# A change to a kernel

A Trainium2 kernel in raw Bass. Each change is traced through the code before it is run; then its result is given, and at the end why.

## The inputs

The reference program's inputs, by name, type and shape:

~~~text
x: float32 [3125, 128]
src: int32 [103125]
dst: int32 [103125]
L0_gnn_Wl1: float32 [128, 128]
L0_gnn_bl1: float32 [128]
L0_gnn_Wr1: float32 [128, 128]
L0_gnn_Wl2: float32 [128, 128]
L0_gnn_bl2: float32 [128]
L0_gnn_Wr2: float32 [128, 128]
L1_gnn_W_self: float32 [128, 128]
L1_gnn_b_self: float32 [128]
L1_gnn_W_neigh: float32 [128, 128]
L1_gnn_b_neigh: float32 [128]
L2_gnn_W_neigh1: float32 [128, 128]
L2_gnn_W_self1: float32 [128, 128]
L2_gnn_b_self1: float32 [128]
L2_gnn_W_neigh2: float32 [128, 128]
L2_gnn_W_self2: float32 [128, 128]
L2_gnn_b_self2: float32 [128]
L2_gnn_W_neigh3: float32 [128, 128]
L2_gnn_W_self3: float32 [128, 128]
L2_gnn_b_self3: float32 [128]
L3_gnn_Wq: float32 [128, 128]
L3_gnn_bq: float32 [128]
L3_gnn_Wk: float32 [128, 128]
L3_gnn_bk: float32 [128]
L3_gnn_Wv: float32 [128, 128]
L3_gnn_bv: float32 [128]
L3_gnn_Wo: float32 [128, 128]
L3_gnn_bo: float32 [128]
L3_gnn_gamma1: float32 [128]
L3_gnn_beta1: float32 [128]
L3_gnn_gamma2: float32 [128]
L3_gnn_beta2: float32 [128]
~~~

## The kernel

This version passes the check below. Parts that the changes do not touch are left out, as marked.

~~~python
from contextlib import ExitStack
import concourse.bass as bass
from concourse import mybir
F32 = mybir.dt.float32
BF16 = mybir.dt.bfloat16
I32 = mybir.dt.int32
ALU = mybir.AluOpType
ACT = mybir.ActivationFunctionType
AX = mybir.AxisListType
ENG = mybir.EngineType
P = 128
N = 3125
E = 103125
D = 128
# ... lines 15 to 41 left out
AHEAD = 4
# ... lines 43 to 51 left out
LAG = {0: (0, 1, 0, 2), 1: (0, 1, 0, 3), 2: (1, 2, 3, 3), 3: (1, 2, 0, 2), 4: (0, 0, 0, 1), 5: (0, 0, 0, 1), 6: (0, 1, 0, 1)}
# ... lines 53 to 70 left out
    def slot(self, n=2):
        return self.c % n
    def count(self, engine, sem, held=None):
# ... lines 74 to 77 left out
    def landed(self, engine, sems, held=None):
# ... lines 79 to 86 left out
        self.engine, self.sem, self.steps, self.turned = engine, sem, 0, 0
# ... lines 88 to 95 left out
    def step(self, ins):
        self.start(ins)
        self.settle()
# ... lines 99 to 108 left out
        before = chain.steps
# ... lines 110 to 118 left out
        before = chain.steps
# ... lines 120 to 183 left out
def phase(nc, stack, tag="", clear=False):
    handles = []
    def sb(name, shape, dt=F32):
        return stack.enter_context(nc.sbuf_tensor(name + tag, shape, dt))
    def ps(name, n):
        return [stack.enter_context(nc.psum_tensor(f"{name}{i}{tag}", [P, 512], F32)) for i in range(n)]
    def sem(name):
        if not clear:
            return stack.enter_context(nc.semaphore(name + tag))
# ... lines 193 to 199 left out
    return sb, ps, sem
def build_counts(nc, t, v, counts):
# ... lines 202 to 204 left out
    with ExitStack() as ctx:
        sb, ps, sem = phase(nc, ctx, "_build", clear=True)
# ... lines 207 to 223 left out
        share = ps("share", 2 * GB)
# ... lines 225 to 252 left out
        consts, start_ready, keys_ready = sem("consts"), sem("start_ready"), sem("keys_ready")
# ... lines 254 to 265 left out
        def _(sp):
# ... lines 267 to 289 left out
        def _(pool):
# ... lines 291 to 295 left out
            nc.gpsimd.memset(one[:, :], 1.0).then_inc(consts, 1)
# ... lines 297 to 314 left out
            def either_over():
                chain.step(nc.gpsimd.tensor_tensor(col_over, col_over, pair_over[:, :], ALU.add))
            def edges_over():
                chain.step(nc.gpsimd.tensor_tensor(col_over, col_over, is_edge, ALU.mult))
            def any_fails():
                pool.wait_ge(flat_tested, 1)
                nc.gpsimd.tensor_tensor(test[:, 0, :], test[:, 0, :], col_over, ALU.add).then_inc(all_tested, 1)
# ... lines 322 to 337 left out
        def _(dve):
# ... lines 339 to 361 left out
            dve.wait_ge(consts, 1)
# ... lines 363 to 370 left out
            chain.step(nc.vector.scalar_tensor_tensor(key[:, :], src_tile[:, :], float(WP), pair_rel[:, :], ALU.mult, ALU.add))
            chain.step(nc.vector.tensor_copy(low_b, low[:, :]))
            nc.vector.tensor_scalar(key_b, key[:, :], float(-MID), None, ALU.add).then_inc(keys_ready, 1)
# ... lines 374 to 396 left out
            def turn(k, last=False, flag=False):
                for j in range(UB // GB):
# ... lines 399 to 403 left out
                    _, first = nc.values_load_multi_w_load_instructions(
                        pair_starts[:, :, bass.ds(k * (UB // 2) + j * (GB // 2), GB // 2), 0], engines=(ENG.DVE,), min_val=0,
                        max_val=NA - WP, skip_runtime_bounds_check_because="bounded above by the min, below by the node numbers")
                    for i in range(GB):
# ... lines 408 to 411 left out
                        nc.vector.tensor_tensor(window, share[GB * j + i][:, 0:KW].rearrange("p (t w) -> p t w", w=WP), window,
                                                ALU.add).then_inc(column_sums, 1)
# ... lines 414 to 427 left out
        def _(act):
            act.wait_ge(zero_ready, 1)
            nc.scalar.activation(zeros_act, zero[:, :].to_broadcast([P, ends[3] - ends[2]]), ACT.Copy).then_inc(act_zeroed, 1)
            act.wait_ge(consts, 1)
# ... lines 432 to 449 left out
            def step(g):
                two_squares(g + 1)
                one_hot(g)
                other_squares(g + 1)
# ... lines 454 to 463 left out
        def _(pe):
# ... lines 465 to 485 left out
def dense_layers(nc, t, v, counts, by_edge=False):
    RING = 4
    with ExitStack() as ctx:
        sb, ps, sem = phase(nc, ctx, "_by_edge" if by_edge else "", clear=by_edge)
# ... lines 490 to 514 left out
        z_bank, t_bank, d_bank = ps("z_bank", AHEAD), ps("t_bank", 2), ps("d_bank", 2)
# ... lines 516 to 520 left out
        consts = sem("pass_consts")
# ... lines 522 to 617 left out
                def step(dt):
                    first = dt.k is None and dt.c == 0
                    if not (p == 0 and dt.k is None and dt.c < 2):
                        load_next(p, dt)
                    if p and first:
                        sp.wait_ge(d_done, NT * p)
                        sp.wait_ge(s_ready, NT * p)
                        if p < 6:
                            load_weights(p + 1)
                    stage(lambda d: store_x(p, d), dt, LAG[p][0] + 1)
                    stage(lambda d: store_h(p, d), dt, LAG[p][1] + 1)
                    stage(lambda d: store(p, d), dt, min(LAG[p][3] + 2, PEELED - 1))
                    stage(lambda d: store_queries(p, d), dt, PEELED - 1)
# ... lines 631 to 637 left out
        def pool_passes(pool, passes):
            chain = pool_chain
            if 0 in passes:
# ... lines 641 to 643 left out
                nc.gpsimd.memset(inv_root[:, :], -0.5).then_inc(consts, 1)
                pool.wait_ge(consts, 1)
# ... lines 646 to 659 left out
            def deviation(p, dt):
                n = nth(ALL, p, dt)
                if p in X_IN:
                    k = nth(X_IN, p, dt)
                    (k + 1).count(pool, var_ready, held)
                    chain.step(nc.gpsimd.tensor_scalar(col(n, VE), col(n, MV.start + 1), EPS_LN, None, ALU.add))
# ... lines 666 to 671 left out
            def self_term(p, dt):
# ... lines 673 to 677 left out
                nc.gpsimd.tensor_tensor(s_out[:, n.slot(), 0:D], ys[:, n.slot(), D:2 * D], bias[p % 2][:, 0:D],
                                        ALU.add).then_inc(s_ready, 1)
            for p in passes:
                if p:
                    weights_landed(pool, p)
                if p == 2:
                    nc.gpsimd.tensor_tensor(bias[0][:, 0:D], bias[0][:, 0:D], bias[0][:, D:2 * D], ALU.add).then_inc(bias_summed, 1)
                    pool.wait_ge(bias_summed, 1)
                def step(dt):
                    new_x, norm, _, last = LAG[p]
                    if p < 6:
                        stage(lambda d: self_term(p, d), dt, last + 1)
                    stage(lambda d: h_norm(p, d), dt, norm)
                    stage(lambda d: deviation(p, d), dt, new_x)
                    stage(lambda d: sum_norm(p, d), dt, 0)
                over_tiles(chain, step, LAG[p][3] + 1)
        def tensor_passes(pe, passes):
            chain = pe_chain
            pe.wait_ge(consts, 1)
            def transpose(p, dt):
# ... lines 698 to 700 left out
                nc.tensor.transpose(t_bank[n.slot()][:, 0:P], h[:, n.slot(), :], v.ident[:, :]).then_inc(t_done, 1)
# ... lines 702 to 730 left out
            begun_sources = [[0] * AHEAD for _ in range(PASSES + 1)]
# ... lines 732 to 787 left out
                def step(dt):
                    if p and (dt.k is not None or dt.c < NT):
                        neighbour_sum(p, dt)
                        return
                    filling = dt.k is None and NT <= dt.c and 0 < p < 6 and not by_edge
                    if filling and dt.c == NT:
                        begin(p + 1, FILL[p][0])
                    stage(lambda d: transpose(p, d), dt, TURNED[p])
                    if filling:
                        begin(p + 1, FILL[p][1])
                    stage(lambda d: products(p, d), dt, TURNED[p])
                    if filling:
                        begin(p + 1, FILL[p][2])
                    if p == 0 and not by_edge:
                        stage(source_for_first_tiles, dt, PEELED - 1)
# ... lines 803 to 805 left out
        def scalar_passes(act, passes):
            chain = act_chain
            act.wait_ge(consts, 1)
# ... lines 809 to 812 left out
            def turned(p, dt):
# ... lines 814 to 816 left out
                nc.scalar.activation(hT[:, n.slot(), :], t_bank[n.slot()][:, 0:P], ACT.Copy).then_inc(hT_ready, 1)
# ... lines 818 to 886 left out
                def step(dt):
                    new_x, norm, log, last = LAG[p]
                    if p in (0, 1, 6):
                        stage(lambda d: turned(p, d), dt, TURNED[p])
                    stage(lambda d: log_map(p, d), dt, log)
                    if norm:
                        stage(lambda d: next_h(p, d), dt, norm)
                    stage(lambda d: tanh(p, d), dt, new_x)
                    if p not in (0, 1, 6):
                        stage(lambda d: turned(p, d), dt, TURNED[p])
                    stage(lambda d: second(p, d), dt, last)
                    stage(lambda d: sum_squares(p, d), dt, 0)
                    stage(lambda d: logs(p, d), dt, norm)
                    if p == 6:
                        stage(lambda d: query_part(p, d), dt, last + 2)
                    if not norm:
                        stage(lambda d: next_h(p, d), dt, norm)
                over_tiles(chain, step, LAG[p][3] + 2 * (p == 6))
        def vector_passes(dve, passes):
# ... lines 906 to 908 left out
            def new_out(p, dt):
                n = nth(ALL, p, dt)
                this = out[:, n.slot(), :]
                if p:
# ... lines 913 to 920 left out
                    nc.vector.tensor_reduce(z_sum[:, :], z[:, 0:YW].rearrange("p (k d) -> p d k", k=PARTS), AX.X,
                                            ALU.add).then_inc(z_read, 1)
# ... lines 923 to 926 left out
                    nc.vector.scalar_tensor_tensor(this, z_sum[:, :], inv_now, s_in[:, k.slot(), :], ALU.mult,
                                                   ALU.add).then_inc(out_ready, 1)
            def new_x(p, dt):
# ... lines 930 to 935 left out
                if p:
# ... lines 937 to 947 left out
                    if p == 6:
                        nc.vector.tensor_tensor(x_now, this, x_now, ALU.add).then_inc(x_ready, 1)
                    else:
                        nc.vector.scalar_tensor_tensor(x_now, this, col(n, FAC), x_now, ALU.mult, ALU.add).then_inc(x_ready, 1)
# ... lines 952 to 990 left out
            def biased(p, dt):
# ... lines 992 to 996 left out
                chain.step(nc.vector.tensor_tensor(qkv[:, dt.slot(), 0:2 * D], d_bank[n.slot()][:, 0:2 * D], bias[p % 2][:, :], ALU.add))
                nc.vector.tensor_tensor(qkv[:, dt.slot(), 2 * D:3 * D], d_bank[n.slot()][:, 2 * D:3 * D], bq, ALU.add).then_inc(qkv_ready, 1)
# ... lines 999 to 1024 left out
                def step(dt):
                    if p == 0:
                        input_step(dt)
                        return
                    x, norm, log, last = LAG[p]
                    stage(lambda d: log_factor(p, d), dt, log)
                    if norm > x:
                        stage(lambda d: norm_bias(p, d), dt, norm)
                    if x:
                        stage(lambda d: new_x(p, d), dt, x)
                    stage(lambda d: new_out(p, d), dt, 0)
                    stage(lambda d: log_argument(p, d), dt, norm)
                    if not x:
                        stage(lambda d: new_x(p, d), dt, x)
                    stage(lambda d: second(p, d), dt, last + 1 + 2 * (p == 6))
                    if p == 6:
                        stage(lambda d: biased(p, d), dt, last + 1)
                over_tiles(chain, step, LAG[p][3] + 1 + 2 * (p == 6))
        def run(passes):
            with nc.Block() as block:
                block.sync(lambda sp: sync_passes(sp, passes))
                block.gpsimd(lambda pool: pool_passes(pool, passes))
                block.tensor(lambda pe: tensor_passes(pe, passes))
                block.scalar(lambda act: scalar_passes(act, passes))
                block.vector(lambda dve: vector_passes(dve, passes))
        if not by_edge:
            run(ALL)
            return
        for p in ALL:
            if p:
                sum_by_edge(nc, t, v, counts, z_bank[0], y3[(p - 1) % 2], f"_{p}")
            run((p,))
def attention(nc, t, v, counts):
    RG = GS
    LEAD_OF_GATHERS = 3
# ... lines 1060 to 1065 stand in the diff
    with ExitStack() as ctx:
        room = Room(counts)
        sb, ps, sem = phase(nc, ctx)
        rows_kv = room.take("rows_kv", [P, RG, GC, 2 * D])
        rel_wide = room.take("rel_wide", [P, 2, GE], BF16)
        node_of_edge = room.take("spread", [P, 2, GE], BF16)
        pick = room.take("pick", [P, MR, GC, P])
        msg = room.take("msg", [P, MR, GC, TW])
        prod = room.take("prod", [P, WIDE])
        queries = room.take("queries", [P, 2, QN, D], BF16)
        shift = room.take("shift", [P, 2, P])
        total = room.take("total", [P, 2, TW])
        h_in, x_in = room.take("h_in", [P, 2, D]), room.take("x_in", [P, 2, D])
        h1, h2 = room.take("h1", [P, D]), room.take("h2", [P, 2, D])
        n2, n2T = room.take("n2", [P, D]), room.take("n2T", [P, D])
        out_sum, res = room.take("out_sum", [P, D]), room.take("res", [P, 2, D])
        src_cols = sb("a_src", [P, NC], I32)
        rel_cols = sb("a_rel", [P, NC])
        index = sb("a_index", [P, RG, GC], I32)
        score, clipped = sb("a_score", [P, 2, GC * H]), sb("a_clipped", [P, 2, GC * H])
        first_wide = sb("a_first", [P, LEAD + NG + 4], I32)
# ... lines 1087 to 1092 stand in the diff
        eps, inv_root = sb("a_eps", [P, 1]), sb("a_inv_root", [P, 1])
        query_lane, over = sb("a_query_lane", [P, 1]), sb("a_over", [P, 1])
        apart, one = sb("a_apart", [P, 2, GC * P], BF16), sb("a_one", [P, 1])
        wo = sb("a_wo", [P, D])
        gamma1, beta1 = sb("a_gamma1", [P, D]), sb("a_beta1", [P, D])
# ... lines 1098 to 1104 stand in the diff
        gathered = [sem(f"a_gathered{i}") for i in range(RG)]
        consts, lane_ready = sem("a_consts"), sem("a_lane")
        index_ready, spread_ready, shift_ready = sem("a_index"), sem("a_spread"), sem("a_shift")
        q_done, prod_done, sum_done, clip_done, exp_done = (sem(f"a_{n}") for n in ("q_done", "prod", "sum", "clip", "exp"))
        pick_done, msg_done, agg_done, acc_done, total_ready = (sem(f"a_{n}") for n in ("pick", "msg", "agg", "acc", "total"))
        h1_ready, var1, rstd1, var2, rstd2 = (sem(f"a_{n}") for n in ("h1", "var1", "rstd1", "var2", "rstd2"))
        n2_ready, t_done, n2T_ready, c_done, res_ready = (sem(f"a_{n}") for n in ("n2", "t_done", "n2T", "c_done", "res"))
        dve_steps, act_steps, pool_steps = sem("a_dve"), sem("a_act"), sem("a_pool")
        held = sem("a_held")
        block = ctx.enter_context(nc.Block())
        def steps_from(i, k=None):
            return Num(i, k, PAIR), Num(i // GS, k, 2), i % GS
        def sub(s):
            return s.k is not None or 0 <= s.c < NS
        def group(g):
            return g.k is not None or 0 <= g.c < NG
        def by_power(g):
            return g.k is None and g.c >= NG - 2
        def over_steps(step, chain=None, per_turn=0):
            for i in range(PAIR):
                step(*steps_from(i))
            def turn(k):
                for i in range(PAIR):
                    step(*steps_from(PAIR + i, k))
            turns = NG // 2 - 2
            if chain is None:
                return turn, turns
# ... lines 1132 to 1136 left out
        def _(sp):
# ... lines 1138 to 1140 left out
            def bases(pair, k=None):
                at = pair * 2 if k is None else k * 2 + pair * 2
                _, regs = nc.values_load_multi_w_load_instructions(
# ... lines 1144 to 1146 left out
                _, query_regs = nc.values_load_multi_w_load_instructions(
# ... lines 1148 to 1189 left out
            _, first_bases = nc.values_load_multi_w_load_instructions(
                v.query_bases[0:1, 0:QN], engines=(ENG.SP,), min_val=0, max_val=QLAST,
                skip_runtime_bounds_check_because="bounded above by the min, below by the node numbers")
            load_queries(Num(0), first_bases)
            sp.dma_start(wo[:, :], t["L3_gnn_Wo"]).then_inc(w_ld, 16)
            sp.dma_start(bo[:, :], t["L3_gnn_bo"].rearrange("(a n) -> a n", a=1)).then_inc(w_ld, 16)
            sp.dma_start(gamma1[:, :], t["L3_gnn_gamma1"].partition_broadcast(P)).then_inc(w_ld, 16)
            sp.dma_start(beta1[:, :], t["L3_gnn_beta1"].partition_broadcast(P)).then_inc(w_ld, 16)
            sp.dma_start(gamma2[:, :], t["L3_gnn_gamma2"].rearrange("(p a) -> p a", a=1)).then_inc(w_ld, 16)
            sp.dma_start(beta2[:, :], t["L3_gnn_beta2"].rearrange("(p a) -> p a", a=1)).then_inc(w_ld, 16)
            for i in range(2):
                turn(Num(i), regs, i)
            with sp.Fori(0, NG // 2 - 2) as k:
                regs = bases(1, k)
                for i in range(2):
                    turn(Num(2 + i, k, 2), regs, i)
            for p in range(NG // 2 - 1, NG // 2 + 1):
                regs = bases(p)
                for i in range(2):
                    turn(Num(2 * p + i), regs, i)
            sp.wait_ge(out_st, NG * 16 + 16)
        @block.gpsimd
        def _(pool):
            nc.gpsimd.iota(iota[:, :].bitcast(I32), [[1, P]], base=0, channel_multiplier=0).then_inc(consts, 1)
            pool.wait_ge(consts, 1)
            nc.gpsimd.tensor_copy(iota[:, :], iota[:, :].bitcast(I32)).then_inc(consts, 1)
            nc.gpsimd.memset(total[:, 1, :], 0.0).then_inc(consts, 1)
            nc.gpsimd.memset(ones_row[:, :], 1.0).then_inc(consts, 1)
            nc.gpsimd.memset(eps[:, :], EPS_LN).then_inc(consts, 1)
# ... lines 1219 to 1224 stand in the diff
                    (s - (RG - 1)).count(pool, msg_done, held)
                    (s - (LEAD_OF_GATHERS - 1)).count(pool, prod_done, held)
                    preloaded = s.k is None and s.c < RG - 1
                    for c in range(GC):
                        column = v.first_index[:, s.c * GC + c:s.c * GC + c + 1] if preloaded else index[:, j, c:c + 1]
                        nc.gpsimd.indirect_dma_start(rows_kv[:, j, c, :], None, v.kv,
                                                     bass.IndirectOffsetOnAxis(column, 0)).then_inc(gathered[j], 16)
            turn, turns = over_steps(step)
            with pool.Fori(0, turns) as k:
                turn(k)
            tail(step)
            chain = Chain(pool, pool_steps)
            chain.step(nc.gpsimd.memset(inv_root[:, :], -0.5))
            for g in range(NG - 2, NG):
                for i, (var, ready) in enumerate(((var1, rstd1), (var2, rstd2))):
                    pool.wait_ge(var, g + 1)
                    chain.step(nc.gpsimd.tensor_scalar(stat[:, i, LOG:LOG + 1], stat[:, i, MV.start + 1:MV.stop], EPS_LN, None, ALU.add))
                    nc.gpsimd.tensor_tensor(stat[:, i, RSTD:RSTD + 1], stat[:, i, LOG:LOG + 1], inv_root[:, :],
                                            ALU.pow).then_inc(ready, 1)
        @block.scalar
        def _(act):
            chain = Chain(act, act_steps)
            act.wait_ge(src_ld, 16)
            def stage_index(s, j):
                nc.scalar.activation(index[:, j, :], src_cols[:, bass.ds(s.value(GC), GC)], ACT.Copy).then_inc(index_ready, 1)
            act.wait_ge(consts, 6)
            def square(s, g, j):
# ... lines 1252 to 1268 left out
            def step(s, g, j):
                if group(g + 1):
                    squared = square(s + GS, g + 1, j)
                if sub(s):
                    (s + 1).count(act, clip_done)
                    (s - (MR - 1)).count(act, agg_done)
                    nc.scalar.activation(msg[:, s.slot(MR), :, D:TW], clipped[:, s.slot(), :].rearrange("p (c h) -> p c h", c=GC),
                                         ACT.Exp).then_inc(exp_done, 1)
                if sub(s + (RG - 1)):
                    stage_index(s + (RG - 1), (j - 1) % RG)
                if group(g + 1):
                    one_hot(s + GS, g + 1, j, squared)
                g1, g2 = g - 1, g - 2
                ending = g.k is None and g.c == NG
                if j == (0 if ending else 2) and group(g1):
                    (g1 + 1).count(act, acc_done)
                    (g1 - 1).count(act, h1_ready)
                    nc.scalar.activation(total[:, g1.slot(), :], acc_bank[g1.slot()][:, 0:TW], ACT.Copy).then_inc(total_ready, 1)
                if j == 0 and group(g2):
                    (g2 + 1).count(act, t_done)
                    g2.count(act, c_done)
                    nc.scalar.activation(n2T[:, :], t_bank[:, 0:P], ACT.Identity, bias=beta2[:, :], scale=gamma2[:, :]).then_inc(n2T_ready, 1)
                if j == 3 and group(g1) and not by_power(g1):
                    rstd(g1, 0, var1, rstd1)
                if j == 4 and group(g1) and not by_power(g1):
                    rstd(g1, 1, var2, rstd2)
            over_steps(step, chain, 4 + PAIR)
# ... lines 1296 to 1302 stand in the diff
                    (s + 1).count(pe, spread_ready)
                    if j == 0:
                        pe.wait_ge(q_ld[g.slot()], (g.c // 2 + 1) * 16 * QN * PARTS if g.k is None else
                                   g.k * (16 * QN * PARTS) + (g.c // 2 + 1) * 16 * QN * PARTS)
                    (s - (QB - 1)).count(pe, prod_done)
                    for c in range(GC):
                        ins = nc.tensor.matmul(q_bank[s.slot(QB)][:, c * P:c * P + P],
                                               node_of_edge[0:PARTS * QW, g.slot(), (j * GC + c) * P:(j * GC + c) * P + P],
                                               queries[0:PARTS * QW, g.slot(), j * QN // GS, :], start=True, stop=True)
                    ins.then_inc(q_done, 1)
            def step(s, g, j):
                spread(s + QUERIES_AHEAD, g + (j + QUERIES_AHEAD) // GS, (j + QUERIES_AHEAD) % GS)
                s2 = s - 2
                if sub(s2):
                    ga = g if j >= 2 else g - 1
                    if j == 2:
                        (ga - 1).count(pe, total_ready)
                    (s2 + 1).count(pe, msg_done)
                    (s2 + 1).count(pe, pick_done)
                    (s2 + 1).count(pe, exp_done)
                    for c in range(GC):
                        ins = nc.tensor.matmul(acc_bank[ga.slot()][:, 0:TW], pick[:, s2.slot(MR), c, :], msg[:, s2.slot(MR), c, :],
                                               start=j == 2 and c == 0, stop=False)
                    ins.then_inc(agg_done, 1)
                g1, g2 = g - 1, g - 2
                ending = g.k is None and g.c == NG
                if j == (0 if ending else 1) and group(g1):
                    (g1 + 1).count(pe, shift_ready)
                    g1.count(pe, total_ready)
                    nc.tensor.matmul(acc_bank[g1.slot()][:, 0:TW], shift[:, g1.slot(), :], total[:, (g1 - 1).slot(), :],
                                     start=False, stop=True).then_inc(acc_done, 1)
                if j == 0 and group(g2):
                    (g2 + 1).count(pe, n2_ready)
                    g2.count(pe, n2T_ready)
                    nc.tensor.transpose(t_bank[:, 0:P], n2[:, :], v.ident[:, :]).then_inc(t_done, 1)
# ... lines 1338 to 1345 stand in the diff
            with pe.Fori(0, turns) as k:
                turn(k)
            tail(step)
        @block.vector
        def _(dve):
            chain = Chain(dve, dve_steps)
            dve.wait_ge(cols_ld, 32)
            dve.wait_ge(consts, 8)
            chain.step(nc.vector.tensor_copy(query_lane[:, :], v.lane[:, :]))
            for n in range(1, PARTS):
                chain.step(nc.vector.tensor_scalar(over[:, :], v.lane[:, :], float(n * QW), float(-QW), ALU.is_ge, ALU.mult))
                chain.step(nc.vector.tensor_tensor(query_lane[:, :], query_lane[:, :], over[:, :], ALU.add))
            chain.settle()
            dve.sem_inc(lane_ready, 1)
            chain.step(nc.vector.tensor_scalar(based[:, :], first_wide[:, :], float(LASTBASE), None, ALU.min))
            chain.step(nc.vector.tensor_tensor(shift_col[:, :], based[:, LEAD - 1:LEAD - 1 + NG], based[:, LEAD:LEAD + NG], ALU.subtract))
            chain.step(nc.vector.tensor_scalar(shift_col[:, :], shift_col[:, :], v.lane[:, :], None, ALU.add))
            def shift_nodes(g):
                (g - 1).count(dve, acc_done)
                nc.vector.tensor_tensor(shift[:, g.slot(), :], iota[:, :],
                                        shift_col[:, bass.ds(g.value(), 1)].to_broadcast([P, P]), ALU.is_equal).then_inc(shift_ready, 1)
            def attended(g):
                tot = total[:, g.slot(), :]
                (g + 1).count(dve, total_ready)
                chain.step(nc.vector.tensor_tensor(den[:, 0, :], tot[:, D:TW], thousandth[:, :].to_broadcast([P, H]), ALU.add))
                chain.step(nc.vector.reciprocal(den[:, 1, :], den[:, 0, :]))
                chain.step(nc.vector.tensor_tensor(h1[:, :].rearrange("p (h d) -> p h d", h=H), tot[:, 0:D].rearrange("p (h d) -> p h d", h=H),
                                                   den[:, 1, :].unsqueeze(2).to_broadcast([P, H, DH]), ALU.mult))
                g.landed(dve, h_ld)
                nc.vector.tensor_tensor(h1[:, :], h1[:, :], h_in[:, g.slot(), :], ALU.add).then_inc(h1_ready, 1)
# ... lines 1376 to 1378 left out
                nc.vector.bn_aggr(stat[:, 0, MV], stat[:, 0, BN]).then_inc(var1, 1)
            def normed(y, x, i):
                return nc.vector.scalar_tensor_tensor(y, x, stat[:, i, MV.start:MV.start + 1],
                                                      stat[:, i, RSTD:RSTD + 1].to_broadcast([P, D]), ALU.subtract, ALU.mult)
            def refine(i):
                var, root = stat[:, i, MV.start + 1:MV.stop], stat[:, i, RSTD:RSTD + 1]
                step_ = stat[:, i, LOG:LOG + 1]
                chain.step(nc.vector.scalar_tensor_tensor(step_, var, EPS_LN, root, ALU.add, ALU.mult))
                chain.step(nc.vector.scalar_tensor_tensor(step_, step_, -0.5, root, ALU.mult, ALU.mult))
                chain.step(nc.vector.scalar_tensor_tensor(root, step_, 1.5, root, ALU.add, ALU.mult))
            def first_norm(g):
                h2_now = h2[:, g.slot(), :]
                (g + 1).count(dve, rstd1)
                if not by_power(g):
                    refine(0)
                chain.step(normed(h2_now, h1[:, :], 0))
                chain.step(nc.vector.tensor_tensor(h2_now, h2_now, gamma1[:, :], ALU.mult))
                chain.step(nc.vector.tensor_tensor(h2_now, h2_now, beta1[:, :], ALU.add))
                chain.step(nc.vector.bn_stats(stat[:, 1, BN], h2_now))
                dve.sem_inc(held, 1)
                nc.vector.bn_aggr(stat[:, 1, MV], stat[:, 1, BN]).then_inc(var2, 1)
            def second_norm(g):
                (g + 1).count(dve, rstd2)
                if not by_power(g):
                    refine(1)
                g.count(dve, t_done)
# ... lines 1405 to 1411 stand in the diff
            dve.wait_ge(w_ld, 96)
            dve.wait_ge(consts, 5)
            def step(s, g, j):
                s1 = s - 1
                if sub(s):
                    turn = (s.c // RG + 1) * 16 * GC
                    dve.wait_ge(gathered[j], turn if s.k is None else s.k * (PAIR // RG * 16 * GC) + turn)
                    (s + 1).count(dve, q_done)
                    nc.vector.tensor_tensor(prod[:, :].rearrange("p (c d) -> p c d", c=GC), q_bank[s.slot(QB)][:, :].rearrange("p (c d) -> p c d", c=GC),
                                            rows_kv[:, j, :, 0:D], ALU.mult).then_inc(prod_done, 1)
                    (s - (MR - 1)).count(dve, agg_done)
                    nc.vector.tensor_tensor(pick[:, s.slot(MR), :, :], rel_cols[:, bass.ds(s.value(GC), GC)].unsqueeze(2).to_broadcast([P, GC, P]),
                                            iota[:, :].unsqueeze(1).to_broadcast([P, GC, P]), ALU.is_equal).then_inc(pick_done, 1)
                    (s + 1).count(dve, prod_done)
                    nc.vector.tensor_reduce(score[:, s.slot(), :], prod[:, :].rearrange("p (n d) -> p n d", d=DH), AX.X,
                                            ALU.add).then_inc(sum_done, 1)
                if sub(s1):
                    (s1 + 1).count(dve, exp_done)
                    wide = msg[:, s1.slot(MR), :, :]
                    nc.vector.tensor_tensor(wide[:, :, 0:D].rearrange("p c (h d) -> p c h d", h=H),
                                            rows_kv[:, (j - 1) % RG, :, D:2 * D].rearrange("p c (h d) -> p c h d", h=H),
                                            wide[:, :, D:TW].unsqueeze(3).to_broadcast([P, GC, H, DH]), ALU.mult).then_inc(msg_done, 1)
                if sub(s):
                    (s + 1).count(dve, sum_done)
                    nc.vector.scalar_tensor_tensor(clipped[:, s.slot(), :], score[:, s.slot(), :], -5.0,
                                                   five[:, :].to_broadcast([P, GC * H]), ALU.max, ALU.min).then_inc(clip_done, 1)
                g1, g2 = g - 1, g - 2
                if j == 0 and group(g):
                    shift_nodes(g)
                ending = g.k is None and g.c == NG
                if j == (0 if ending else 3) and group(g1):
                    attended(g1)
                if j == (1 if ending else 2) and group(g2):
                    result(g2)
                if j == (2 if ending else 4) and group(g1):
                    first_norm(g1)
                if j == (3 if ending else 5) and group(g1):
                    second_norm(g1)
            over_steps(step, chain, 2 * 15)
            tail(step)
def add_by_edge(nc, t, v, sb, stack, tag, bank, table=None):
    attend = table is None
    _, _, sem = phase(nc, stack, f"_ge{tag}", clear=True)
# ... lines 1455 to 1465 left out
    same, before = sb("same", [P, P], dt), sb("before", [P, P])
# ... lines 1467 to 1471 left out
    cols_in, consts, low_ready, zeroed, tables_ready, landed, row_in, staged = (sem(n) for n in ("cols_in", "consts", "low_ready", "zeroed", "tables_ready", "landed", "row_in", "staged"))
# ... lines 1473 to 1482 left out
    with nc.Block() as block:
        @block.sync
        def _(sp):
            sp.dma_start(src_cols[:, :], t["src_cols"]).then_inc(cols_in, 16)
            sp.dma_start(dst_cols[:, :], t["dst_cols"]).then_inc(cols_in, 16)
            sp.wait_ge(consts, 1)
# ... lines 1489 to 1500 left out
        def _(pool):
# ... lines 1502 to 1505 left out
            nc.gpsimd.affine_select(out=lower[:, :], in_=ones[:, :], compare_op=ALU.is_gt, fill=0.0, base=0,
                                    pattern=[[-1, P]], channel_multiplier=1).then_inc(consts, 1)
# ... lines 1508 to 1523 left out
        def _(act):
# ... lines 1525 to 1535 left out
        def _(pe):
# ... lines 1537 to 1545 left out
        def _(dve):
# ... lines 1547 to 1551 left out
            dve.wait_ge(consts, 1)
            def chunk(k):
# ... lines 1554 to 1559 left out
                chain.step(nc.vector.scalar_tensor_tensor(target[:, :], dup[:, :], float(2 * PAD_DST), dst_f[:, at], ALU.mult, ALU.add))
                if attend:
                    dve.wait_ge(got, k * (16 * GATHERS) + 16 * GATHERS)
                    chain.step(nc.vector.tensor_tensor(prod[:, :], rows_in[:, 0:D], q_rows[:, :], ALU.mult))
                    chain.step(nc.vector.tensor_reduce(score[:, :], prod[:, :].rearrange("p (h d) -> p h d", h=H), AX.X, ALU.add))
# ... lines 1565 to 1571 left out
                    nc.vector.tensor_tensor(new[:, :], bank[:, 0:TW], old[:, :], ALU.add).then_inc(new_ready, 1)
                else:
                    nc.vector.tensor_reduce(count[:, :], same[:, :], AX.X, ALU.add).then_inc(msg_ready, 1)
# ... lines 1575 to 1577 left out
                    chain.step(nc.vector.tensor_reduce(part_sum[:, :], bank[:, 0:YW].rearrange("p (k d) -> p d k", k=PARTS), AX.X, ALU.add))
                    chain.step(nc.vector.tensor_tensor(new[:, 0:D], part_sum[:, :], old[:, 0:D], ALU.add))
                    nc.vector.tensor_scalar(new[:, D:TW], old[:, D:TW], count[:, :], None, ALU.add).then_inc(new_ready, 1)
# ... lines 1581 to 1586 left out
def attention_by_edge(nc, t, v, work):
    with ExitStack() as ctx:
# ... lines 1589 to 1593 left out
        with ExitStack() as edge:
            sb, ps, sem = phase(nc, edge, clear=True)
            rows_, wide = sb("gs_rows", [P, TW]), sb("gs_wide", [P, D])
            bank, = ps("gs_bank", 1)
            ld, widened, done, copied, held = (sem(f"gs_{n}") for n in ("ld", "widened", "done", "copied", "held"))
            with nc.Block() as block:
                @block.sync
                def _(sp):
# ... lines 1602 to 1607 left out
                def _(dve):
# ... lines 1609 to 1613 left out
                def _(pe):
# ... lines 1615 to 1619 left out
                def _(act):
# ... lines 1621 to 1625 left out
def finish(nc, t, v, sums, tag=""):
    with ExitStack() as ctx:
        sb, ps, sem = phase(nc, ctx, tag)
        RING = 4
# ... lines 1630 to 1632 left out
        wo = sb("wo", [P, D])
        vectors = {n: sb(f"f_{n}", [P, D]) for n in ("bo", "gamma1", "beta1", "gamma2", "beta2")}
# ... lines 1635 to 1639 left out
        h2 = sb("f_h2", [P, RING, D])
        n2 = sb("f_n2", [P, RING, D])
        n2T = sb("f_n2T", [P, 2, D])
        prod, total = sb("f_prod", [P, 2, D]), sb("f_total", [P, 2, D])
        ones_row = sb("f_ones", [1, P])
# ... lines 1645 to 1647 left out
        a_bank, b_bank, c_bank = ps("fa_bank", 2), ps("fb_bank", 2), ps("fc_bank", 2)
        w_in, consts = sem("f_w_in"), sem("f_consts")
        h_ld, x_ld, st = sems("f_h_ld"), sems("f_x_ld"), sems("f_st")
        attn_ready, a_done, a_read, norm2_ready, n2_ready, b_done, n2T_ready, c_done, prod_ready, total_ready, res_ready = (
            sem(f"f_{n}") for n in ("attn_ready", "a_done", "a_read", "norm2_ready", "n2_ready",
                                    "b_done", "n2T_ready", "c_done", "prod_ready", "total_ready", "res_ready"))
# ... lines 1654 to 1658 left out
        def _(sp):
            sp.dma_start(wo[:, :], t["L3_gnn_Wo"]).then_inc(w_in, 16)
# ... lines 1661 to 1671 left out
            def step(dt):
                stage(load_h, dt, 0)
                stage(load_x, dt, 1)
                stage(store, dt, LAST)
# ... lines 1676 to 1680 left out
        def _(pool):
            chain = Chain(pool, pool_steps)
            chain.step(nc.gpsimd.memset(ones_row[:, :], 1.0))
            nc.gpsimd.memset(inv_root[:, :], -0.5).then_inc(consts, 1)
            pool.wait_ge(consts, 1)
            pool.wait_ge(w_in, 16 * 6)
            def deviation(i):
                def one(dt):
                    s = stat[:, i, dt.slot(RING), :]
                    (dt + 1).count(pool, var_ready[i], held)
                    chain.step(nc.gpsimd.tensor_scalar(s[:, VE:VE + 1], s[:, MV.start + 1:MV.stop], EPS_LN, None, ALU.add))
                    nc.gpsimd.tensor_tensor(s[:, RSTD:RSTD + 1], s[:, VE:VE + 1], inv_root[:, :], ALU.pow).then_inc(rstd_ready[i], 1)
                return one
            def scale(dt):
# ... lines 1695 to 1697 left out
                nc.gpsimd.tensor_tensor(n2_now, n2_now, vectors["beta2"][:, :], ALU.add).then_inc(n2_ready, 1)
            def result(dt):
# ... lines 1700 to 1702 left out
                nc.gpsimd.tensor_tensor(res[:, dt.slot(RING), :], total[:, dt.slot(), :], x_in[:, dt.slot(RING), :],
                                        ALU.add).then_inc(res_ready, 1)
            def step(dt):
                stage(deviation(0), dt, FIRST)
                stage(scale, dt, SECOND + 1)
                stage(result, dt, LAST)
                stage(deviation(1), dt, SECOND)
            over_tiles(chain, step, LAST)
        @block.tensor
        def _(pe):
            pe.wait_ge(w_in, 16 * 6)
            pe.wait_ge(consts, 1)
# ... lines 1715 to 1722 left out
            def product(dt):
                (dt + 1).count(pe, n2T_ready)
                (dt - 1).count(pe, prod_ready)
                nc.tensor.matmul(c_bank[dt.slot()][:, 0:D], n2T[:, dt.slot(), :], wo[:, :], start=True, stop=False)
                nc.tensor.matmul(c_bank[dt.slot()][:, 0:D], ones_row[:, :], vectors["bo"][0:1, :], start=False,
                                 stop=True).then_inc(c_done, 1)
            def step(dt):
                stage(transpose_values, dt, 0)
                stage(transpose_normed, dt, SECOND + 1)
                stage(product, dt, SECOND + 1)
            over_tiles(Chain(pe, sp_steps), step, LAST)
        @block.scalar
        def _(act):
            def copy(dt):
                (dt + 1).count(act, b_done)
                (dt - 1).count(act, c_done)
                nc.scalar.activation(n2T[:, dt.slot(), :], b_bank[dt.slot()][:, 0:P], ACT.Copy).then_inc(n2T_ready, 1)
            def relu(dt):
                (dt + 1).count(act, c_done)
                (dt - 1).count(act, total_ready)
                nc.scalar.activation(prod[:, dt.slot(), :], c_bank[dt.slot()][:, 0:D], ACT.Relu).then_inc(prod_ready, 1)
            def step(dt):
                stage(relu, dt, LAST)
                stage(copy, dt, SECOND + 1)
            over_tiles(Chain(act, act_steps), step, LAST)
        @block.vector
        def _(dve):
            chain = Chain(dve, dve_steps)
            dve.wait_ge(w_in, 16 * 6)
            def step(dt):
# ... lines 1753 to 1755 left out
                h1_now, h2_now = h1[:, first.slot(RING), :], h2[:, second.slot(RING), :]
# ... lines 1757 to 1762 left out
                if on[1]:
                    (first + 1).count(dve, a_done)
                    first.landed(dve, h_ld)
                    nc.vector.tensor_tensor(h1_now, a_bank[first.slot()][:, 0:P], h_in[:, first.slot(RING), :],
                                            ALU.add).then_inc(a_read, 1)
                if on[0]:
                    at = bass.ds(values.value(P), P)
                    den_step = chain.start(nc.vector.tensor_scalar(den[:, :], sums[:, 1, at], 0.001, None, ALU.add))
# ... lines 1771 to 1784 left out
                if on[2]:
                    chain.wait(gamma_step)
                    beta_step = chain.start(nc.vector.tensor_tensor(h2_now, h2_now, vectors["beta1"][:, :], ALU.add))
# ... lines 1788 to 1791 left out
                if on[3]:
                    (third - (RING - 1)).count(dve, b_done)
                    normed(h2[:, third.slot(RING), :], third, 1, n2[:, third.slot(RING), :]).then_inc(norm2_ready, 1)
# ... lines 1795 to 1797 left out
                if on[4]:
                    (last + 1).count(dve, prod_ready)
                    (last - 1).count(dve, res_ready)
                    nc.vector.tensor_tensor(total[:, last.slot(), :], prod[:, last.slot(), :], h2[:, last.slot(RING), :],
                                            ALU.add).then_inc(total_ready, 1)
# ... lines 1803 to 1842 left out
~~~

## The check

Each version is built for the chip and then run in the instruction-level simulator with its race detector on. The run must end, and the outputs must be finite and agree with the reference within bounds. A version can fail by a data race, a semaphore race, a deadlock, NaN or inf, wrong values, a read of memory that it has not written, or a refusal by the build. The simulator fills memory that was never written with NaN and refuses most reads of bytes that still belong to an earlier tile.

## Change 1, to the kernel above

~~~diff
--- before.py
+++ after.py
@@ -1060,6 +1060,7 @@
     QUERIES_AHEAD = 2
     QB = 4
     MR = 6
+    IDLE_PRODUCTS = 8
     PAIR = 2 * GS
     WIDE = GC * P
     BN, MV, LOG, RSTD = slice(0, 6), slice(6, 8), 8, 9
@@ -1087,6 +1088,7 @@
         based = sb("a_based", [P, LEAD + NG + 4])
         shift_col = sb("a_shift_col", [P, NG])
         den = sb("a_den", [P, 2, H])
+        still = sb("a_still", [P, 4 * P], BF16)
         five, thousandth = sb("a_five", [P, 1]), sb("a_thousandth", [P, 1])
         stat = sb("a_stat", [P, 2, 12])
         iota = sb("a_iota", [P, P])
@@ -1098,7 +1100,7 @@
         gamma2, beta2 = sb("a_gamma2", [P, 1]), sb("a_beta2", [P, 1])
         bo, ones_row = sb("a_bo", [1, D]), sb("a_ones", [1, P])
         q_bank, acc_bank = ps("aq_bank", QB), ps("acc_bank", 2)
-        (t_bank,), (c_bank,) = ps("at_bank", 1), ps("ac_bank", 1)
+        (t_bank,), (idle_bank,) = ps("at_bank", 1), ps("aidle_bank", 1)
         src_ld, cols_ld, w_ld = sem("a_src_ld"), sem("a_cols_ld"), sem("a_w_ld")
         wide_ld, q_ld, h_ld, x_ld = ([sem(f"{n}{i}") for i in range(2)] for n in ("a_wide_ld", "a_q_ld", "a_h_ld", "a_x_ld"))
         out_st = sem("a_out_st")
@@ -1219,6 +1221,7 @@
             nc.gpsimd.memset(one[:, :], 1.0).then_inc(consts, 1)
             nc.gpsimd.memset(five[:, :], 5.0).then_inc(consts, 1)
             nc.gpsimd.memset(thousandth[:, :], 0.001).then_inc(consts, 1)
+            nc.gpsimd.memset(still[:, :], 0.0).then_inc(consts, 1)
             def step(s, g, j):
                 if sub(s):
                     (s - (RG - 2)).count(pool, index_ready, held)
@@ -1296,7 +1299,7 @@
             tail(step)
         @block.tensor
         def _(pe):
-            pe.wait_ge(consts, 5)
+            pe.wait_ge(consts, 9)
             pe.wait_ge(w_ld, 96)
             def spread(s, g, j):
                 if sub(s):
@@ -1338,8 +1341,10 @@
                 if j == 1 and group(g2):
                     (g2 + 1).count(pe, n2T_ready)
                     g2.count(pe, res_ready)
-                    nc.tensor.matmul(c_bank[:, 0:D], n2T[:, :], wo[:, :], start=True, stop=False)
-                    nc.tensor.matmul(c_bank[:, 0:D], ones_row[:, :], bo[:, :], start=False, stop=True).then_inc(c_done, 1)
+                    nc.tensor.matmul(t_bank[:, P:P + D], n2T[:, :], wo[:, :], start=True, stop=False)
+                    nc.tensor.matmul(t_bank[:, P:P + D], ones_row[:, :], bo[:, :], start=False, stop=True).then_inc(c_done, 1)
+                for _ in range(IDLE_PRODUCTS):
+                    nc.tensor.matmul(idle_bank[:, 0:3 * P], still[:, 0:P], still[:, P:4 * P], start=True, stop=True)
             for i in range(QUERIES_AHEAD):
                 spread(Num(i), Num(0), i)
             turn, turns = over_steps(step)
@@ -1405,7 +1410,7 @@
                 normed(n2[:, :], h2[:, g.slot(), :], 1).then_inc(n2_ready, 1)
             def result(g):
                 (g + 1).count(dve, c_done)
-                chain.step(nc.vector.scalar_tensor_tensor(out_sum[:, :], c_bank[:, 0:D], 0.0, h2[:, g.slot(), :], ALU.max, ALU.add))
+                chain.step(nc.vector.scalar_tensor_tensor(out_sum[:, :], t_bank[:, P:P + D], 0.0, h2[:, g.slot(), :], ALU.max, ALU.add))
                 g.landed(dve, x_ld)
                 dve.wait_ge(out_st, (g + 1).value(16))
                 nc.vector.tensor_tensor(res[:, g.slot(), :], out_sum[:, :], x_in[:, g.slot(), :], ALU.add).then_inc(res_ready, 1)
~~~

### Trace

1. Hunks in order.
 - Constant `IDLE_PRODUCTS = 8`.
 - New SBUF tensor `still`, [P, 512] BF16, 1,024 bytes per partition.
 - PSUM: `c_bank` is dropped and `idle_bank` takes its place.
 - Pool: one more `memset`, on `still`, which increments `consts`.
 - PE start: `consts` wait goes from 5 to 9.
 - PE step: the product and bias matmuls move to `t_bank[:, P:P + D]`. Eight matmuls per step go into `idle_bank[:, 0:3 * P]`.
 - DVE `result`: reads `t_bank[:, P:P + D]` instead of `c_bank[:, 0:D]`.

2. Banks. `q_bank` 4, `acc_bank` 2, `t_bank` 1, `idle_bank` 1 make 8, as before. `idle_bank[:, 0:384]` is 1,536 bytes, inside one 2 KiB bank. `t_bank` is [P, 512] F32, so columns 128 to 255 exist, and the transpose uses 0 to 127. No column is shared.

3. SBUF. `still` adds 1 KiB. The total depends on `Room`, on the counts storage and on the left-out `v` tensors, so it cannot be formed from the printed lines. Growth is small against about 208 KiB usable; a small risk stays.

4. Count of `consts`. Pool issues iota (1), `tensor_copy` (2), `total` (3), `ones_row` (4), `eps` (5), `one` (6), `five` (7), `thousandth` (8), `still` (9). PE's `wait_ge(consts, 9)` therefore ends only after the zeros are written. Can it block forever? The nine precede Pool's `step`, and the only wait among them is `pool.wait_ge(consts, 1)`, met by iota. It ends.

5. Do the waits at 6 (ACT) and 8 (DVE) still mean what they meant? The new increment comes last. Could it arrive before the eighth and let DVE through without `thousandth`? The Trainium skill's TensorE page gives GPSIMD as strict FIFO per Q7 core, and its GPSIMD page says an instruction completes when all eight cores have. Each core finishes its share of the eighth before the ninth, so completion of the ninth implies completion of the eighth. Value 8 has one meaning.

6. Operands of the idle matmul. Stationary `still[:, 0:P]` is 128 by 128 BF16, moving `still[:, P:4 * P]` is 128 by 384 BF16, output 128 by 384 F32 in PSUM. All legal; moving width is below 512. Contents are zeros from the `memset`, so no NaN is read. Each has `start=True, stop=True`, so no group stays open, and nothing reads the bank. Repeated writes are all from PE, whose matmuls start and complete in program order.

7. Neighbours on PE. The idle products stand after every semaphore-bearing instruction of the step. `ins.then_inc(agg_done, 1)` remains on its own matmul. The `acc_bank` group stays open across them, but the idle `start=True` clears written bits only in its own bank. `acc_bank`'s bits survive.

8. Shared `t_bank`: written bits. Transpose for g2 at j = 0, product at j = 1. The product's `start=True` clears bits of the whole bank, not data, and ACT has already copied columns 0 to 127: PE waits `(g2 + 1).count(pe, n2T_ready)`. The bias matmul with `start=False` immediately follows the product, so its columns have the bit set and it accumulates. Nothing lies between those two; the next transpose comes a group later, with no pending group there.

9. Shared `t_bank`: PE product against ACT's read. For g2 = 0, at g = 2: transpose increments `t_done` to 1, ACT reads and increments `n2T_ready` to 1, and the product waits for 1. The two engines do not meet in the bank.

10. Shared `t_bank`: the next transpose against DVE's read. Formerly the transpose touched another bank, and it waits only for `n2_ready` and `n2T_ready`, not for `res_ready`. Can transpose(1) at g = 3, j = 0 run while DVE is in `result(0)`? Transpose(1) needs `n2_ready` = 2, which comes from `second_norm(1)`, issued by DVE at g = 2, j = 5. `result(0)` is issued at g = 2, j = 2, and its PSUM read is in `chain.step(...)`, whose body is `self.start(ins)` then `self.settle()`: DVE waits for that read to finish before going on. The inserted read is thus complete before `n2_ready` reaches 2.

11. Middle trip, any g in the loop: `result(g-2)` at j = 2, `second_norm(g-1)` at j = 5, transpose(g-1) at g+1, j = 0 with `n2_ready` = g. Same order holds. Ending, g = NG: DVE does `attended(NG-1)` at j = 0, `result(NG-2)` at j = 1, `second_norm(NG-1)` at j = 3. PE's transpose(NG-1) is at g = NG + 1, j = 0 and needs `n2_ready` = NG. Again after `result(NG-2)`.

12. Last trip: at g = NG + 1 the product of NG-1 waits `g2.count(pe, res_ready)`, value NG-1, so DVE's previous result is done. `result(NG-1)` follows `c_done` = NG. No transpose comes later.

13. DVE against ACT in one bank × quadrant, reads included. ACT's read for g2 + 1 waits `t_done` = g2 + 2, and that transpose follows DVE's read of g2 by steps 10 and 11. DVE's read for g2 waits `c_done`, whose product followed ACT's read of g2. They alternate.

14. Do the added orders close a cycle? PE gains no wait inside the loop. DVE `second_norm(g)` waits `t_done` = g, met by transpose(g-1), whose own waits name nothing from later groups. Only wait times change.

15. DVE operand: `scalar_tensor_tensor` takes one tensor from PSUM, `t_bank`, and `h2` from SBUF, with immediate 0.0. Allowed. Shapes are [P, 128] on both sides, and the values equal the former `c_bank` values.

16. Block end. The last idle matmuls carry no increment. Whether a later phase could touch that bank depends on what the block's end does and on lines left out. `out_st` is waited for by SP, and no result depends on these matmuls.

17. Weighing. The riskiest new access is PE's next transpose into a bank that DVE still reads. It is closed by `chain.step` in `result` together with `(g2 + 1).count(pe, n2_ready)`. Left over are the unsummed 1 KiB and the unsignalled tail matmuls, neither shown to fail. The forecast is that the version passes.

Verdict before the run: it passes the check (chance of passing: 89 in 100).

### Result

The version passed the check. It also gave the right result on a Trainium2 chip.

## Why change 1 passed

A near version failed with a data race:

~~~text
PsumBankConflict: PSUM bank conflict (core 0): Activation READ(at_bank0) and the earlier PE WRITE(at_bank0) both use PSUM bank 6, partitions 0-31, and nothing orders them: the earlier instruction is PE instruction #5152 and engine Activation is only synchronized with PE instructions through #5144.
Prior Instruction I-15146 :  PE Matmult out=[dt.float32@at_bank0_set+128:[[512, 128], [1, 384]]] in=[dt.bfloat16@a_still_set+128:[[512, 128], [1, 384]], dt.bfloat16@a_still_set:[[512, 128], [1, 128]]] start_tensor_calc=True stop_tensor_calc=True tile_size=(128, 128) tile_position=(0, 0) 
[cut]
~~~

From that version to this one:

~~~diff
--- before.py
+++ after.py
@@ -1101,5 +1101,5 @@
         bo, ones_row = sb("a_bo", [1, D]), sb("a_ones", [1, P])
         q_bank, acc_bank = ps("aq_bank", QB), ps("acc_bank", 2)
-        (t_bank,), (c_bank,) = ps("at_bank", 1), ps("ac_bank", 1)
+        (t_bank,), (idle_bank,) = ps("at_bank", 1), ps("aidle_bank", 1)
         src_ld, cols_ld, w_ld = sem("a_src_ld"), sem("a_cols_ld"), sem("a_w_ld")
         wide_ld, q_ld, h_ld, x_ld = ([sem(f"{n}{i}") for i in range(2)] for n in ("a_wide_ld", "a_q_ld", "a_h_ld", "a_x_ld"))
@@ -1342,8 +1342,8 @@
                     (g2 + 1).count(pe, n2T_ready)
                     g2.count(pe, res_ready)
-                    nc.tensor.matmul(c_bank[:, 0:D], n2T[:, :], wo[:, :], start=True, stop=False)
-                    nc.tensor.matmul(c_bank[:, 0:D], ones_row[:, :], bo[:, :], start=False, stop=True).then_inc(c_done, 1)
+                    nc.tensor.matmul(t_bank[:, P:P + D], n2T[:, :], wo[:, :], start=True, stop=False)
+                    nc.tensor.matmul(t_bank[:, P:P + D], ones_row[:, :], bo[:, :], start=False, stop=True).then_inc(c_done, 1)
                 for _ in range(IDLE_PRODUCTS):
-                    nc.tensor.matmul(t_bank[:, P:4 * P], still[:, 0:P], still[:, P:4 * P], start=True, stop=True)
+                    nc.tensor.matmul(idle_bank[:, 0:3 * P], still[:, 0:P], still[:, P:4 * P], start=True, stop=True)
             for i in range(QUERIES_AHEAD):
                 spread(Num(i), Num(0), i)
@@ -1411,5 +1411,5 @@
             def result(g):
                 (g + 1).count(dve, c_done)
-                chain.step(nc.vector.scalar_tensor_tensor(out_sum[:, :], c_bank[:, 0:D], 0.0, h2[:, g.slot(), :], ALU.max, ALU.add))
+                chain.step(nc.vector.scalar_tensor_tensor(out_sum[:, :], t_bank[:, P:P + D], 0.0, h2[:, g.slot(), :], ALU.max, ALU.add))
                 g.landed(dve, x_ld)
                 dve.wait_ge(out_st, (g + 1).value(16))
~~~

The rule is on the skill's PSUM page: two engines must not touch one PSUM bank in the same 32-partition quadrant at the same time, even at disjoint columns. The message applies it to "PSUM bank 6, partitions 0-31".

In the near version the idle products wrote `t_bank[:, P:4 * P]`. At j = 0 they follow the transpose, whose `t_done` releases ACT's read of `t_bank[:, 0:P]`. They carry no increment and wait for nothing. The message names PE #5152 with ACT synchronized only through #5144, a gap of 8, equal to `IDLE_PRODUCTS`. #5144 is likely that transpose.

Here `idle_bank` takes those writes, and no other engine reads or writes it. To free a bank, the product moves to `t_bank[:, P:P + D]`, where every access is ordered. The product waits `(g2 + 1).count(pe, n2T_ready)`, so ACT's read is over. DVE's read waits `(g + 1).count(dve, c_done)`.

The weakest place is the next transpose, which does not wait for `res_ready`. It waits for `n2_ready`, which `second_norm` raises after `result` of the previous group has finished its `chain.step` on the PSUM read.

The trace in hindsight. Step 10 decided the case, with step 11 for the middle and ending trips: `result(0)` at g = 2, j = 2 precedes `second_norm(1)` at g = 2, j = 5, which releases transpose(1). Steps 9 and 13 cover ACT, and step 6 covers the idle bank. 

The pass settles the space doubt of step 3: the build accepted 1,024 more bytes per partition. It also answers step 16 for this program: the unsignalled products at the tail raised no fault in the simulator, and the chip gave the right result. Both steps had rested on left-out lines.

To carry over. When matmuls without semaphores are added to a PE stream, check that their whole PSUM bank, not only their columns, is untouched by ACT and DVE, or that every access of ACT and DVE to it is ordered against them. When another product is moved into a shared bank to make room, follow each reader's completion to the next PE write there.
